# A change to a kernel

A Trainium2 kernel in raw Bass. Each change is traced through the code before it is run; then its result is given, and at the end why.

## The inputs

From the reference program:

~~~python
kernel_name = 'mk_flamingo_gated_d1_seqx_r4_4a680b'
~~~

The reference program's inputs, by name, type and shape:

~~~text
x: float32 [16, 256, 256]
ctx_1024: float32 [16, 256, 256]
g_xattn: float32 [1]
g_ffn: float32 [1]
L0_xattn_Wq: float32 [256, 256]
L0_xattn_bq: float32 [256]
L0_xattn_Wk: float32 [256, 256]
L0_xattn_bk: float32 [256]
L0_xattn_Wv: float32 [256, 256]
L0_xattn_bv: float32 [256]
L0_xattn_Wo: float32 [256, 256]
L0_xattn_bo: float32 [256]
L0_ffn_w_gate: float32 [768, 256]
L0_ffn_w_up: float32 [768, 256]
L0_ffn_w_down: float32 [256, 768]
~~~

## The kernel

This version passes the check below. Parts that the changes do not touch are left out, as marked.

~~~python
from contextlib import ExitStack
import concourse.bass as bass
from concourse import mybir
ALU = mybir.AluOpType
ACT = mybir.ActivationFunctionType
AX = mybir.AxisListType
F32 = mybir.dt.float32
F16 = mybir.dt.float16
I16 = mybir.dt.int16
I32 = mybir.dt.int32
U16 = mybir.dt.uint16
RMAX = bass.bass_isa.ReduceOp.absmax
P = 128
# ... lines 14 to 16 left out
MS = 64.0
HD = 16
NH = 16
PAIRS = NH // 2
QMAX = 32767.0
BLOCK = 32
LEVELS = 65536.0
def attention(nc, t, x, ctx, out):
# ... lines 25 to 33 stand in the diff
    ov = out.rearrange("b (p t) d -> b p t d", t=KT)
    rec_dram = nc.dram_tensor("rec_dram", (2, 4, 4 * S), F32, kind="Internal").ap()
    with ExitStack() as es:
        def sb(name, shape, dt):
            return es.enter_context(nc.sbuf_tensor(name, shape, dt))
        def pb(name, shape, dt):
            return es.enter_context(nc.psum_tensor(name, shape, dt))
        def sem(name):
            return es.enter_context(nc.semaphore(name))
        ident = sb("ident", [P, P], F32)
        wfall = sb("wfall", [P, 3, 2, D], F32)
        wf = {n: wfall[:, i] for i, n in enumerate("qkv")}
        wh = {n: sb("wh_" + n, [P, 2, D], F16) for n in "qkv"}
        wl = {n: sb("wl_" + n, [P, 2, D], F16) for n in "qkv"}
        wof = sb("wof", [P, 2, D], F32)
        woh = sb("woh", [P, 2, D], F16)
        wol = sb("wol", [P, 2, D], F16)
# ... lines 51 to 54 left out
        bo = sb("bo", [P, D], F32)
        tbo = sb("tbo", [P, D], F32)
# ... lines 57 to 61 left out
        xt = sb("xt", [P, 3, KT, D], F32)
        ct = sb("ct", [P, 2, 2, S], F32)
        xn = sb("xn", [P, KT, D], F32)
# ... lines 65 to 68 left out
        xh = sb("xh", [P, 2, S], F16)
        xl = sb("xl", [P, 2, S], F16)
        ch = sb("ch", [P, 2, S], F16)
        cl = sb("cl", [P, 2, S], F16)
        qk = sb("qk", [P, 4, 2, S], F16)
        kst = sb("kst", [97, 3, PAIRS, S], F16)
        qst = sb("qst", [97, 3, 2, PAIRS, S], F16)
# ... lines 76 to 79 left out
        ot = sb("ot", [P, 2, 2, 2, S], F32)
        den = sb("den", [P, 32], F32)
        rec = sb("rec", [P, 32], F32)
        recb = sb("recb", [P, 2, S], F32)
        at = sb("at", [P, 2, 2, S], F32)
        ah = sb("ah", [P, 2, S], F16)
        al = sb("al", [P, 2, S], F16)
        xr = sb("xr", [P, 2, KT, D], F32)
        xb = sb("xb", [P, KT, D], F32)
        y = sb("y", [P, KT, D], F32)
# ... lines 90 to 93 left out
        lmaxs = sb("lmaxs", [P, NB], F32)
        lmax = sb("lmax", [P, 1], F32)
        F = t["w_gate"].shape[0]
        NW = F * D // P
# ... lines 98 to 109 left out
        misc = [pb(f"misc{i}", [P, 2, S], F32) for i in range(2)]
        ident_set = sem("ident_set")
        vt_set = sem("vt_set")
        ones_set = sem("ones_set")
# ... lines 114 to 124 left out
        bias_scaled = sem("bias_scaled")
        gate_done = sem("gate_done")
        gate_scaled = sem("gate_scaled")
# ... lines 128 to 148 left out
        xt_done = sem("xt_done")
        xh_done = sem("xh_done")
        xl_done = sem("xl_done")
        ch_done = sem("ch_done")
        cl_done = sem("cl_done")
        q_done = sem("q_done")
        qh_done = sem("qh_done")
        ql_done = sem("ql_done")
        k_done = sem("k_done")
        kh_done = sem("kh_done")
        kl_done = sem("kl_done")
        v_done = sem("v_done")
        v_taken = sem("v_taken")
        stack_loaded = [sem(f"stack_loaded{i}") for i in range(2)]
# ... lines 163 to 165 left out
        top_done = [sem(f"top_done{i}") for i in range(2)]
# ... lines 167 to 171 left out
        den_loaded = sem("den_loaded")
        rec_done = sem("rec_done")
        rec_written = sem("rec_written")
        rec_loaded = sem("rec_loaded")
        packed = [sem(f"packed{i}") for i in range(2)]
        at_done = sem("at_done")
        ah_done = sem("ah_done")
        al_done = sem("al_done")
        xr_loaded = [sem(f"xr_loaded{i}") for i in range(2)]
        xb_done = sem("xb_done")
        o_done = sem("o_done")
        y_done = sem("y_done")
        y_stored = sem("y_stored")
        stats2_done = sem("stats2_done")
        mv2_done = sem("mv2_done")
        ve2_done = sem("ve2_done")
        rstd2_done = sem("rstd2_done")
        ln_done = sem("ln_done")
# ... lines 190 to 208 stand in the diff
            def load_x(b):
                if b >= 3:
                    sp.wait_ge(xn_ready, b - 2)
                sp.dma_start(xt[:, b % 3], xv[b]).then_inc(x_loaded[b % 3], 16)
            def load_c(b):
                if b >= 2:
                    sp.wait_ge(cl_done, b - 1)
                    sp.wait_ge(ch_done, b - 1)
                sp.dma_start(ct[:, b % 2], cv[b]).then_inc(c_loaded[b % 2], 16)
            def load_weights(i):
                name, cols = (("w_gate", D), ("w_up", D), ("w_down", F))[i]
                sp.dma_start(wn[i].rearrange("p (f d) -> p f d", d=cols),
                             t[name].rearrange("(f p) d -> p f d", p=P)).then_inc(wn_loaded[i], 16)
            def stack_q(b):
                n = b % 3
                sp.wait_ge(ql_done, b + 1)
                if b >= 3:
                    sp.wait_ge(st_done, UNITS * (b - 2))
                sp.wait_ge(qst_zeroed, min(b + 1, 3))
                for r in range(2):
                    for d, i in enumerate((0, 0, 1)):
                        lo = 32 * d + r
                        sp.dma_start(qst[lo:lo + 31:2, n, r].rearrange("p j q -> p (j q)"),
                                     qk[r:P:2, i].rearrange("p h q -> p (h q)")).then_inc(stack_loaded[b % 2], 16)
            def stack_k(b):
                n = b % 3
                sp.wait_ge(kl_done, b + 1)
                for d, i in enumerate((2, 3, 2)):
                    sp.dma_start(kst[32 * d:32 * d + 32, n].rearrange("p j q -> p (j q)"),
                                 qk[:, i].rearrange("p h q -> p (h q)")).then_inc(stack_loaded[b % 2], 16)
            def load_tops(b, hf):
                sp.wait_ge(top_done[hf], b + 1)
                for r in range(2):
                    sp.dma_start(qst[96:97, b % 3, r, QA * hf:QA * hf + QA, :], mrow[QA * r:QA * r + QA, hf, :]
                                 ).then_inc(top_loaded[hf], 16)
            load_x(0)
            for n in "qkv":
                sp.dma_start(wf[n], t["w" + n].rearrange("(t p) e -> p t e", p=P)).then_inc(w_loaded, 16)
            load_c(0)
            load_x(1)
            sp.dma_start(bqk[:, 0, :], t["bq"]).then_inc(b_loaded, 16)
            sp.dma_start(bqk[:, 1, :], t["bk"]).then_inc(b_loaded, 16)
            load_c(1)
            load_weights(0)
            sp.dma_start(gx[:], t["gx"].rearrange("(o d) -> o d", o=1).broadcast_to((P, 1))).then_inc(g_loaded, 16)
            sp.dma_start(gf[:], t["gf"].rearrange("(o d) -> o d", o=1).broadcast_to((P, 1))).then_inc(g_loaded, 16)
            sp.dma_start(bo[:], t["bo"].rearrange("(o d) -> o d", o=1).broadcast_to((P, D))).then_inc(bo_loaded, 16)
# ... lines 256 to 265 stand in the diff
                    sp.wait_ge(ot_taken, 2 * b + 2)
# ... lines 267 to 273 stand in the diff
                    if b >= 2:
                        sp.wait_ge(at_done, b - 1)
# ... lines 276 to 282 stand in the diff
                    sp.dma_start(recb[:].rearrange("p u q -> p (u q)"),
                                 rec_dram[b % 2].rearrange("c (v o w) -> (c v) o w", v=2, o=1).broadcast_to((8, HD, 2 * S))
                                 ).then_inc(rec_loaded, 16)
# ... lines 286 to 300 stand in the diff
                if g == PREP[2] - 20:
                    sp.wait_ge(w_low, 1)
                    load_weights(2)
            sp.wait_ge(y_stored, 16 * NB)
        @block.tensor
        def _(pe):
# ... lines 307 to 322 left out
            def turn_weights(i, k):
# ... lines 324 to 329 left out
                for f in range(6):
                    if i < 2:
                        at0 = f * D + half_ * P
# ... lines 333 to 336 left out
            def values(b, u):
# ... lines 338 to 340 left out
                if u == 0:
                    pe.wait_ge(v_taken, b + 1)
# ... lines 343 to 350 left out
            for g in STEPS:
                it, j = divmod(g, PAIRS)
                if 0 <= it + 1 < NB:
                    b = it + 1
                    if j == 0:
                        pe.wait_ge(stack_loaded[b % 2], 144 * (b // 2 + 1))
                    for tt in range(KT):
# ... lines 358 to 360 left out
                        for r in range(2):
                            mm = nc.tensor.matmul(s_ps[tt][:, r, :], qst[0:96, b % 3, r, j, tt * P:(tt + 1) * P],
                                                  kst[0:96, b % 3, j, :], start=True, stop=True)
                        mm.then_inc(s_done, 1)
                if 0 <= it < NB:
                    b = it
                    if g == 0:
                        pe.wait_ge(ones_set, 1)
# ... lines 369 to 373 left out
                    for kt in range(KT):
# ... lines 375 to 377 left out
                        nc.tensor.matmul(st_ps[u % 3][:], kst[:, b % 3, j, kt * P:(kt + 1) * P],
                                         qst[:, b % 3, :, j, :], start=True, stop=True).then_inc(st_done, 1)
                if (b := batch(g, V)) is not None:
                    pe.wait_ge(kl_done, before(g, K))
                    pe.wait_ge(v_taken, b)
                    pe.wait_ge(cl_done, b + 1)
                    pe.wait_ge(weights_low, 3)
                    to = bank(g)
                    for tt in range(KT):
                        mm = split_product(to[:, tt, :], lambda k: ch[:, k, tt * P:(tt + 1) * P],
# ... lines 388 to 394 stand in the diff
                    pe.wait_ge(wo_low, 1)
                    to = bank(g)
                    for tt in range(KT):
                        mm = split_product(to[:, tt, :], lambda k: ah[:, k, tt * P:(tt + 1) * P],
                                           lambda k: al[:, k, tt * P:(tt + 1) * P],
                                           lambda k: woh[:, k, :], lambda k: wol[:, k, :])
                    mm.then_inc(o_done, 1)
                if (b := batch(g, Q)) is not None:
                    pe.wait_ge(y_done, before(g, PROJ))
                    pe.wait_ge(ql_done, b)
                    pe.wait_ge(xl_done, b + 1)
                    pe.wait_ge(weights_low, 3)
                    project(bank(g), "q", xh, xl, q_done)
                if (b := batch(g, K)) is not None:
                    pe.wait_ge(top_done[0], before(g, TOP0))
                    pe.wait_ge(kl_done, b)
                    pe.wait_ge(cl_done, b + 1)
                    project(bank(g), "k", ch, cl, k_done)
                if g == -12:
                    pe.wait_ge(bv_spread, 1)
                    pe.wait_ge(wo_loaded, 32)
                    for u in range(2):
                        mm = nc.tensor.matmul(pv_ps[:, 0, :], bvw[:, u, :], wof[:, u, :], start=u == 0, stop=u == 1)
                    mm.then_inc(bvo_done, 1)
                if (b := batch(g, 2)) is not None:
                    if b == 0:
                        pe.wait_ge(gate_scaled, 2)
                        pe.wait_ge(vt_set, 2)
                    values(b, 0)
                if (b := batch(g, 4)) is not None:
                    values(b, 1)
                if (b := batch(g, 6)) is not None:
                    values(b, 2)
                if (b := batch(g, 8)) is not None:
                    values(b, 3)
                if (b := batch(g, TURN)) is not None:
                    pe.wait_ge(top_done[1], before(g, TOP1))
                    pe.wait_ge(xl_done, b)
                    pe.wait_ge(xn_ready, b + 1)
                    to = bank(g)
                    for d in range(2):
                        for tt in range(KT):
                            mm = nc.tensor.transpose(to[:, d, tt * P:(tt + 1) * P], xn[:, tt, d * P:(d + 1) * P], ident[:])
                    mm.then_inc(xt_done, 1)
                if (b := batch(g, TOP0)) is not None:
                    pe.wait_ge(xl_done, before(g, TURN))
                    pe.wait_ge(max_done, UNITS * b + UNITS // 2)
                    turn_tops(b, 0, bank(g))
                if (b := batch(g, TOP1)) is not None:
                    pe.wait_ge(ql_done, before(g, Q))
                    pe.wait_ge(max_done, UNITS * b + UNITS)
                    turn_tops(b, 1, bank(g))
                for i in range(3):
                    if g in (PREP[i] + 5, PREP[i] + 6):
                        if i == 0:
                            pe.wait_ge(ident16_set, 1)
                        else:
                            pe.wait_ge(max_done, UNITS * NB)
                        for k in range(2):
                            turn_weights(i, 2 * (g - PREP[i] - 5) + k)
        @block.scalar
        def _(act):
            def high(i, frm, done):
                for e in range(2):
                    op = nc.scalar.activation(qk[:, 2 * i, e, :], frm[:, e, :], ACT.Identity, bias=bqk_s[:, i, e:e + 1])
                op.then_inc(done, 1)
            def take(b, v):
                act.wait_ge(pv_done, 4 * b + 2 * v + 2)
                if b >= 2:
                    act.wait_ge(at_done, b - 1)
                nc.scalar.copy(ot[:, b % 2, v], pv_ps[:]).then_inc(ot_taken, 1)
            def tops(b, hf):
                act.wait_ge(top_turned[hf], b + 1)
                if b:
                    act.wait_ge(top_loaded[hf], 32 * b)
                frm = bank(PAIRS * b + (TOP0, TOP1)[hf])
                nc.scalar.activation(mrow[:, hf, :], frm[0:8, 0, :], ACT.Copy, scale=1.0 / MS).then_inc(top_done[hf], 1)
            def keep_weights(i, k):
                act.wait_ge(w_turned, 4 * i + k + 1)
                part, half_ = k // 2, k % 2
                frm = (s_ps if i else st_ps)[k % 2][:].rearrange("p a b -> p (a b)").bitcast(F16)[:, 0:F]
                if i < 2:
                    dst = t[("wgt", "wut")[i]][:, part, half_]
                else:
                    dst = t["wdt"][:, part, 3 * half_:3 * half_ + 3].rearrange("p f d -> p (f d)")
                nc.scalar.copy(dst, frm).then_inc(w_kept, 1)
            act.wait_ge(w_loaded, 48)
            for n in "qkv":
# ... lines 483 to 488 stand in the diff
                        act.wait_ge(pv_done, 4 * b + j // 2 - 1)
                    for kt in range(KT):
                        u = UNITS * b + KT * j + kt
# ... lines 492 to 505 stand in the diff
                    act.wait_ge(vt_set, 2)
# ... lines 507 to 531 stand in the diff
                if g == -13:
                    act.wait_ge(g_loaded, 32)
                    nc.scalar.activation(tg[:], gx[:], ACT.Tanh).then_inc(gate_done, 1)
                    nc.scalar.activation(t["tgf"][:], gf[:], ACT.Tanh).then_inc(gate_done, 1)
                    act.wait_ge(wo_loaded, 32)
                    nc.scalar.activation(woh[:], wof[:], ACT.Copy, scale=WS).then_inc(wo_high, 1)
                for i in range(3):
                    if g == PREP[i] + 3:
# ... lines 540 to 542 left out
                        nc.scalar.copy(wq[:, i % 2, 0], wn[i]).then_inc(w_high, 1)
                    if g in (PREP[i] + 5, PREP[i] + 6):
                        for k in range(2):
                            keep_weights(i, 2 * (g - PREP[i] - 5) + k)
        @block.vector
        def _(dve):
            def normal_stats(b):
                dve.wait_ge(x_loaded[b % 3], 16 * (b // 3 + 1))
                for tt in range(KT):
                    nc.vector.bn_stats(stats[:, tt, :], xt[:, b % 3, tt, :]).then_inc(stats_done, 1)
                if b:
                    dve.wait_ge(xn_ready, b)
                dve.wait_ge(stats_done, KT * (b + 1))
                for tt in range(KT):
                    nc.vector.bn_aggr(mv[:, tt, :], stats[:, tt, :]).then_inc(mv_done, 1)
            def blocks(a):
                return a.rearrange("p (k w) -> p k w", w=BLOCK)
            def wide(a):
                return a[:].rearrange("p (k o) -> p k o", o=1).broadcast_to((P, NBLK, BLOCK))
            def block_scales(i):
# ... lines 563 to 565 left out
                nc.vector.tensor_scalar(bs[:], bm[:], 1.0 / 7.0, 1e-12, ALU.mult, ALU.max).then_inc(blk_scaled, 1)
                dve.wait_ge(blk_scaled, 2 * i + 1)
                nc.vector.reciprocal(bi[:], bs[:]).then_inc(blk_inv, 1)
                nc.vector.tensor_scalar(bf[:], bs[:], FS, None, ALU.mult).then_inc(blk_scaled, 1)
            def to_integers(i):
                dve.wait_ge(blk_inv, i + 1)
                nc.vector.tensor_tensor(blocks(wi[:]), blocks(wn[i]), wide(bi), ALU.mult).then_inc(w_int, 1)
                dve.wait_ge(w_int, i + 1)
                nc.vector.tensor_scalar(wi[:], wi[:], 7.0, -8.0, ALU.min, ALU.max).then_inc(w_clipped, 1)
            def from_integers(i):
                dve.wait_ge(w_clipped, i + 1)
                dve.wait_ge(blk_scaled, 2 * i + 2)
                nc.vector.tensor_tensor(blocks(wn[i]), blocks(wi[:]), wide(bf), ALU.mult).then_inc(w_real, 1)
            def low_weights(i):
                dve.wait_ge(w_high, i + 1)
                nc.vector.tensor_tensor(wq[:, i % 2, 1], wn[i], wq[:, i % 2, 0], ALU.subtract).then_inc(w_low, 1)
            def low(i, frm, done):
                for e in range(2):
                    op = nc.vector.scalar_tensor_tensor(out=qk[:, 2 * i + 1, e, :], in0=frm[:, e, :],
                                                        scalar=bqk_s[:, i, e:e + 1], in1=qk[:, 2 * i, e, :],
                                                        op0=ALU.add, op1=ALU.subtract)
                op.then_inc(done, 1)
            nc.vector.memset(half[:], -0.5).then_inc(half_set, 1)
            nc.vector.memset(qst[:, 1].rearrange("p r j q -> p (r j q)").bitcast(I32), 0).then_inc(qst_zeroed, 1)
            normal_stats(0)
            dve.wait_ge(rstd_done, 1)
            for tt in range(KT):
                op = nc.vector.tensor_scalar(xn[:, tt, :], xt[:, 0, tt, :], mv[:, tt, 0:1], rstd[:, tt:tt + 1],
                                             ALU.subtract, ALU.mult)
            op.then_inc(xn_ready, 1)
            nc.vector.memset(qst[:, 2].rearrange("p r j q -> p (r j q)").bitcast(I32), 0).then_inc(qst_zeroed, 1)
            for n, m in zip("qkv", range(3)):
                dve.wait_ge(weights_high, m + 1)
                nc.vector.scalar_tensor_tensor(out=wl[n][:], in0=wf[n][:], scalar=WS, in1=wh[n][:],
                                               op0=ALU.mult, op1=ALU.subtract).then_inc(weights_low, 1)
            dve.wait_ge(b_loaded, 32)
            nc.vector.tensor_scalar(bqk_s[:], bqk[:], WS, None, ALU.mult).then_inc(bias_scaled, 1)
            dve.wait_ge(bias_scaled, 1)
            for g in STEPS:
                it, j = divmod(g, PAIRS)
                if 0 <= it + 1 < NB:
                    b = it + 1
                    for tt in range(KT):
                        dve.wait_ge(s_done, UNITS * b + KT * j + tt + 1)
# ... lines 610 to 660 stand in the diff
                                          ).then_inc(bv_spread, 1)
                    dve.wait_ge(ident_set, 2)
                    nc.vector.tensor_copy(t["ident16"][:], ident[:]).then_inc(ident16_set, 1)
                if g == -10:
                    dve.wait_ge(gate_done, 1)
                    nc.vector.tensor_scalar(tgs[:], tg[:], 1.0 / WS, None, ALU.mult).then_inc(gate_scaled, 1)
                    dve.wait_ge(bvo_done, 1)
                    dve.wait_ge(bo_loaded, 16)
                    nc.vector.tensor_tensor(tbo[:], pv_ps[:, 0, :], bo[:], ALU.add).then_inc(gate_scaled, 1)
                    dve.wait_ge(gate_scaled, 2)
                    nc.vector.tensor_scalar(tbo[:], tbo[:], tg[:, 0:1], None, ALU.mult).then_inc(gate_scaled, 1)
                    dve.wait_ge(wo_high, 1)
                    nc.vector.scalar_tensor_tensor(out=wol[:], in0=wof[:], scalar=WS, in1=woh[:], op0=ALU.mult,
                                                   op1=ALU.subtract).then_inc(wo_low, 1)
                for i in range(3):
                    if g == PREP[i]:
                        block_scales(i)
                    if g == PREP[i] + 1:
                        to_integers(i)
                    if g == PREP[i] + 2:
                        from_integers(i)
                    if g == PREP[i] + 4:
                        low_weights(i)
            dve.wait_ge(lnmax_done, NB)
            nc.vector.tensor_reduce(lmax[:], lmaxs[:], AX.X, ALU.max).then_inc(lmax_done, 1)
        @block.gpsimd
        def _(pool):
            def root(var, eps_out, out_, first, second, b):
                nc.gpsimd.tensor_scalar(eps_out[:], var, EPS, 1.0, ALU.add, ALU.mult).then_inc(first, 1)
                pool.wait_ge(first, b + 1)
                nc.gpsimd.tensor_tensor(out_[:], eps_out[:], half[:], ALU.pow).then_inc(second, 1)
            def normalise(b):
                pool.wait_ge(mv_done, KT * (b + 1))
                root(mv[:, :, 1], ve, rstd, ve_done, rstd_done, b)
                if b:
                    pool.wait_ge(rstd_done, b + 1)
                    pool.wait_ge(xt_done, b)
                    for tt in range(KT):
                        op = nc.gpsimd.tensor_scalar(xn[:, tt, :], xt[:, b % 3, tt, :], mv[:, tt, 0:1],
                                                     rstd[:, tt:tt + 1], ALU.subtract, ALU.mult)
                    op.then_inc(xn_ready, 1)
            nc.gpsimd.memset(ident[:], 0.0).then_inc(ident_set, 1)
            pool.wait_ge(ident_set, 1)
            nc.gpsimd.affine_select(out=ident[:], in_=ident[:], compare_op=ALU.not_equal, fill=1.0, base=0,
                                    pattern=[[-1, P]], channel_multiplier=1).then_inc(ident_set, 1)
            nc.gpsimd.memset(qst[:, 0].rearrange("p r j q -> p (r j q)").bitcast(I32), 0).then_inc(qst_zeroed, 1)
            pool.wait_ge(half_set, 1)
            normalise(0)
            nc.gpsimd.memset(vt[:, :, :, :, HD:32], 0.0).then_inc(vt_set, 1)
# ... lines 710 to 723 stand in the diff
                        pool.wait_ge(rstd2_done, b + 1)
# ... lines 725 to 743 stand in the diff
                    pool.wait_ge(ones_set, 1)
            pool.wait_ge(lmax_done, 1)
            nc.gpsimd.partition_all_reduce(t["lmaxall"][:], lmax[:], P, RMAX).then_inc(all_done, 1)
            pool.wait_ge(all_done, 1)
def feed_forward(nc, t, out):
    NB, S, D = out.shape
    F = t["w_gate"].shape[0]
    KT = S // P
    DT = D // P
    FT = F // P
    CB = 2
    CW = CB * S
    NC = NB // CB
    PR = FT // 2
    ov = out.rearrange("b (p t) d -> b p t d", t=KT)
    with ExitStack() as es:
# ... lines 760 to 770 left out
        ps = es.enter_context(nc.psum_tensor("pairs", [P, 4, 2, CW], F32))
        xi = h3[:].rearrange("p d f w -> p (d f w)")[:, 0:2 * CB * KT * D].bitcast(I16).rearrange(
# ... lines 773 to 829 left out
        def _(pe):
            def turn(c, d):
                pe.wait_ge(x_int, c + 1)
                bank = ps[:, 3, d].bitcast(F16)
                for e in range(DT):
                    for k in range(CB * KT):
                        mm = nc.tensor.transpose(bank[:, e * CW + k * P:e * CW + (k + 1) * P],
# ... lines 837 to 868 left out
            def down(c, d):
                for b in range(CB):
                    pe.wait_ge(h3_done, CB * c + b + 1)
                    pe.wait_ge(z_done, CB * c + b + 1)
                    for tt in range(KT):
                        tok = (b * KT + tt) * P
                        terms = [(l, h, f) for l, h in ((0, 0), (0, 1), (1, 0)) for f in range(FT)]
                        for n, (l, h, f) in enumerate(terms):
# ... lines 877 to 882 left out
                            mm = nc.tensor.matmul(ps[:, 2 + d, b, tt * D:(tt + 1) * D], lh, wdt[:, h, f, :],
# ... lines 884 to 888 left out
        def _(act):
            act.sem_inc(g_kept, PR)
            act.sem_inc(qu_done, PR)
            def high(c, d):
                act.wait_ge(xt_turned, c + 1)
                nc.scalar.copy(xq[:, 0, c], ps[:, 3, d].bitcast(I16).rearrange("p (e w) -> p e w", e=DT)
                               ).then_inc(xt_high, 1)
            high(0, 0)
            def keep(c, d):
                if ahead(c, 1):
                    high(c + 1, 1 - d)
                for p in range(PR):
                    act.wait_ge(g_done, held(act, PR * c + p + 1))
                    nc.scalar.copy(gb[:, c, 2 * p:2 * p + 2, :], ps[:, p]).then_inc(g_kept, 1)
# ... lines 903 to 940 left out
            def last(c, d):
                for b in range(CB):
# ... lines 943 to 947 left out
                    nc.scalar.copy(h3[:, d, :, tok], ib[:, d, :, tok]).then_inc(h3_done, 1)
            rounds(nc.scalar, 0, NC - 1, last)
        @block.vector
        def _(dve):
# ... lines 952 to 956 left out
            def scale(m, unit, imm, s, k):
                linked(nc.vector.tensor_scalar(col(TMP), m, unit, imm / QMAX, ALU.mult, ALU.mult))
                linked(nc.vector.tensor_scalar(col(s), col(TMP), 1e-12, None, ALU.max))
                linked(nc.vector.reciprocal(col(TMP), col(s)))
                linked(nc.vector.tensor_scalar(col(k), col(TMP), unit, imm, ALU.mult, ALU.mult))
# ... lines 962 to 966 left out
            linked(nc.vector.tensor_scalar(col(SX), t["lmaxall"][:], 1.0 / QMAX, 1e-12, ALU.mult, ALU.max))
            linked(nc.vector.reciprocal(col(KX), col(SX)))
            def integers(c, d):
                nc.vector.tensor_scalar(xi[:, d].rearrange("p b t e -> p b (t e)"), words[:, bass.ds(CB * c, CB)],
                                        col(KX), None, ALU.mult).then_inc(x_int, 1)
            def low(c, d):
                dve.wait_ge(xt_high, c + 1)
                nc.vector.tensor_tensor(xq[:, 1, c], ps[:, 3, d].bitcast(I16).rearrange("p (e w) -> p e w", e=DT),
                                        xq[:, 0, c], ALU.subtract).then_inc(xt_low, 1)
# ... lines 976 to 979 left out
            low(0, 0)
            dve.wait_ge(xt_turned, 1)
            integers(2, 0)
            def gate_max(c, d):
                if ahead(c, 1):
                    low(c + 1, 1 - d)
# ... lines 986 to 1001 left out
            def gated(c, d):
                dve.wait_ge(sq_done, c + 1)
                for p in range(PR + 1):
                    if p < PR:
                        nc.vector.tensor_tensor(gb[:, c, 2 * p:2 * p + 2], ia[:, d, 2 * p:2 * p + 2],
                                                ib[:, d, 2 * p:2 * p + 2].bitcast(U16), ALU.mult).then_inc(p2_done, 1)
# ... lines 1008 to 1027 left out
            def products(c, d):
                for p in range(PR + 1):
                    if p < PR:
                        dve.wait_ge(q2_done, PR * c + p + 1)
                        dve.wait_ge(qu_done, PR * c + p + 1 + PR)
                        nc.vector.tensor_tensor(gb[:, c, 2 * p:2 * p + 2], ia[:, d, 2 * p:2 * p + 2],
                                                ib[:, d, 2 * p:2 * p + 2], ALU.mult).then_inc(p3_done, 1)
# ... lines 1035 to 1041 left out
            nc.vector.tensor_tensor(col(KD), col(S2), col(SU), ALU.mult).then_inc(p3_max, 1)
# ... lines 1043 to 1045 left out
            linked(nc.vector.tensor_scalar(col(KD), col(S3), t["tgf"][:, 0:1], 1.0 / FS, ALU.mult, ALU.mult))
            def last_low(c, d):
                for b in range(CB):
# ... lines 1049 to 1051 left out
                    nc.vector.tensor_tensor(ia[:, d, :, tok].bitcast(F16), ib[:, d, :, tok], h3[:, d, :, tok],
                                            ALU.subtract).then_inc(l3_done, 1)
            def residual(c, d):
                for b in range(CB):
                    dve.wait_ge(y_loaded[d], 8 * (c - d) + 16)
                    dve.wait_ge(d_done, CB * c + b + 1 + 2 * CB)
                    nc.vector.scalar_tensor_tensor(out=yb[:, d, b, :], in0=ps[:, 2 + d, b, :], scalar=col(KD),
                                                   in1=yb[:, d, b, :], op0=ALU.mult, op1=ALU.add).then_inc(z_done, 1)
# ... lines 1060 to 1068 left out
        def _(pool):
# ... lines 1070 to 1074 left out
            def body(c, d):
                pool.wait_ge(z_stored[d], held(pool, 8 * CB * (c - d) + 16))
                pool.dma_start(yb[:, d], ov[bass.ds(CB * c, CB)].rearrange("b p t d -> p b (t d)")
# ... lines 1078 to 1080 left out
        def _(sp):
            def body(c, d):
                for b in range(CB):
                    sp.wait_ge(z_done, held(sp, CB * c + b + 1 + 2 * CB))
                    sp.dma_start(ov[CB * c + b], yb[:, d, b].rearrange("p (t d) -> p t d", t=KT)
# ... lines 1086 to 1089 left out
            for d in range(2):
                sp.wait_ge(z_stored[d], held(sp, 16 * NB // 2 + 16))
def build(nc, a, out):
    NB, S, D = out.shape
    F = a["w_gate"].shape[0]
    with ExitStack() as es:
        def sb(name, shape, dt):
            a[name] = es.enter_context(nc.sbuf_tensor(name, shape, dt))
        sb("lnall", [P, NB, S // P * D], F32)
# ... lines 1099 to 1101 left out
        sb("wgt", [P, 2, D // P, F], F16)
        sb("wut", [P, 2, D // P, F], F16)
        sb("wdt", [P, 2, F // P, D], F16)
# ... lines 1105 to 1135 left out
~~~

## The check

Each version is built for the chip and then run in the instruction-level simulator with its race detector on. The run must end, and the outputs must be finite and agree with the reference within bounds. A version can fail by a data race, a semaphore race, a deadlock, NaN or inf, wrong values, a read of memory that it has not written, or a refusal by the build. The simulator fills memory that was never written with NaN and refuses most reads of bytes that still belong to an earlier tile.

## Change 1, to the kernel above

~~~diff
--- before.py
+++ after.py
@@ -25,9 +25,9 @@
     NB, S, D = x.shape
     KT = S // P
     UNITS = PAIRS * KT
-    STEPS = range(-44, PAIRS * NB + 34)
+    STEPS = range(-40, PAIRS * NB + 31)
     QA = 4
-    TURN, Q, K, V, TOP0, TOP1, PROJ = -22, -19, -17, -15, -4, 0, 27
+    TURN, Q, K, V, TOP0, TOP1, PROJ = -18, -15, -13, -11, -4, 0, 23
     PREP = (-15, PAIRS * (NB - 1), PAIRS * (NB - 1) + 5)
     xv = x.rearrange("b (p t) d -> b p t d", t=KT)
     cv = ctx.rearrange("b (k p) s -> b p k s", p=P)
@@ -190,19 +190,13 @@
         lnmax_done = sem("lnmax_done")
         lmax_done = sem("lmax_done")
         all_done = sem("all_done")
-        def late(b):
-            return -6 if b >= NB - 2 else 0
         def batch(g, off):
             b, rest = divmod(g - off, PAIRS)
             return b if rest == 0 and 0 <= b < NB else None
-        def ending(g, off):
-            for b in range(NB):
-                if g == PAIRS * b + off + late(b):
-                    return b
         def before(g, off):
             return min(max(-(-(g - off) // PAIRS), 0), NB)
         def bank(g):
-            return misc[(7 * (g // PAIRS) + (0, 1, 2, 3, 4, 5, 5, 6)[g % PAIRS]) % 2]
+            return misc[(7 * (g // PAIRS) + (0, 1, 1, 2, 3, 4, 5, 6)[g % PAIRS]) % 2]
         block = es.enter_context(nc.Block())
         @block.sync
         def _(sp):
@@ -256,10 +250,11 @@
             sp.dma_start(wof[:], t["wo"]).then_inc(wo_loaded, 16)
             sp.dma_start(bvc[:], t["bv"]).then_inc(wo_loaded, 16)
             for g in STEPS:
-                if (b := batch(g, -32)) is not None and b >= 2:
-                    load_c(b)
-                if (b := batch(g, -15)) is not None:
-                    stack_k(b)
+                if (b := batch(g, -40)) is not None and b >= 2:
+                    load_x(b)
+                if (b := batch(g, 24)) is not None:
+                    sp.wait_ge(y_done, b + 1)
+                    sp.dma_start(ov[b], y[:]).then_inc(y_stored, 16)
                 if (b := batch(g, 1)) is not None:
                     load_tops(b, 1)
                 if (b := batch(g, 10)) is not None:
@@ -267,7 +262,15 @@
                     if b:
                         sp.wait_ge(rec_done, b)
                     sp.dma_start(den[:], ot[HD:P:32, b % 2].rearrange("p v u q -> p (v u q)")).then_inc(den_loaded, 16)
-                if (b := batch(g, 11)) is not None:
+                if (b := batch(g, -13)) is not None:
+                    stack_q(b)
+                if (b := batch(g, -28)) is not None and b >= 2:
+                    load_c(b)
+                if (b := batch(g, -11)) is not None:
+                    stack_k(b)
+                if (b := batch(g, -3)) is not None:
+                    load_tops(b, 0)
+                if (b := batch(g, 14)) is not None:
                     sp.wait_ge(rec_done, b + 1)
                     sp.dma_start(rec_dram[b % 2].rearrange("c (g w) -> (c g) w", w=32), rec[:]).then_inc(rec_written, 16)
                     sp.wait_ge(den_loaded, 16 * (b + 1))
@@ -276,7 +279,6 @@
                     for c in range(4):
                         sp.dma_start(ot[32 * c + HD:32 * c + 32, b % 2, 0], ot[32 * c:32 * c + HD, b % 2, 1]
                                      ).then_inc(packed[b % 2], 16)
-                if (b := batch(g, 12)) is not None:
                     sp.wait_ge(rec_written, 16 * (b + 1))
                     if b:
                         sp.wait_ge(at_done, b)
@@ -286,15 +288,6 @@
                     if b >= 2:
                         sp.wait_ge(xb_done, b - 1)
                     sp.dma_start(xr[:, b % 2], xv[b]).then_inc(xr_loaded[b % 2], 16)
-                if (b := batch(g, -44)) is not None and b >= 2:
-                    load_x(b)
-                if (b := ending(g, 28)) is not None:
-                    sp.wait_ge(y_done, b + 1)
-                    sp.dma_start(ov[b], y[:]).then_inc(y_stored, 16)
-                if (b := batch(g, -3)) is not None:
-                    load_tops(b, 0)
-                if (b := batch(g, -17)) is not None:
-                    stack_q(b)
                 if g == PREP[1] - 20:
                     sp.wait_ge(weights_low, 3)
                     load_weights(1)
@@ -388,7 +381,7 @@
                                            lambda k: cl[:, k, tt * P:(tt + 1) * P],
                                            lambda k: wh["v"][:, k, :], lambda k: wl["v"][:, k, :])
                     mm.then_inc(v_done, 1)
-                if (b := ending(g, PROJ)) is not None:
+                if (b := batch(g, PROJ)) is not None:
                     pe.wait_ge(v_taken, before(g, V))
                     pe.wait_ge(y_done, b)
                     pe.wait_ge(al_done, b + 1)
@@ -483,6 +476,23 @@
                 nc.scalar.activation(wh[n][:], wf[n][:], ACT.Copy, scale=WS).then_inc(weights_high, 1)
             for g in STEPS:
                 it, j = divmod(g, PAIRS)
+                if (b := batch(g, -3)) is not None:
+                    tops(b, 0)
+                if (b := batch(g, 1)) is not None:
+                    tops(b, 1)
+                if (b := batch(g, -14)) is not None:
+                    act.wait_ge(q_done, b + 1)
+                    if b:
+                        act.wait_ge(stack_loaded[(b - 1) % 2], 144 * ((b - 1) // 2 + 1))
+                    act.wait_ge(bias_scaled, 1)
+                    high(0, bank(PAIRS * b + Q), qh_done)
+                if (b := batch(g, -12)) is not None:
+                    act.wait_ge(k_done, b + 1)
+                    high(1, bank(PAIRS * b + K), kh_done)
+                if (b := batch(g, -17)) is not None:
+                    act.wait_ge(xt_done, b + 1)
+                    act.wait_ge(q_done, b)
+                    nc.scalar.copy(xh[:], bank(PAIRS * b + TURN)[:]).then_inc(xh_done, 1)
                 if 0 <= it < NB:
                     b = it
                     if j % 2 == 0 and 4 * b + j // 2 >= 2:
@@ -492,14 +502,11 @@
                         act.wait_ge(st_done, u + 1)
                         nc.scalar.activation(pt[:, (j // 2) % 2, j % 2, kt], st_ps[u % 3][:], ACT.Exp,
                                              scale=1.0 / (WS * WS * HD ** 0.5)).then_inc(exp_done, 1)
-                if (b := batch(g, -16)) is not None:
-                    act.wait_ge(k_done, b + 1)
-                    high(1, bank(PAIRS * b + K), kh_done)
-                if (b := batch(g, 1)) is not None:
-                    tops(b, 1)
+                if (b := batch(g, 5)) is not None:
+                    take(b, 0)
                 if (b := batch(g, 9)) is not None:
                     take(b, 1)
-                if (b := batch(g, -14)) is not None:
+                if (b := batch(g, -10)) is not None:
                     act.wait_ge(v_done, b + 1)
                     if b >= 3:
                         act.wait_ge(pv_done, 4 * (b - 2))
@@ -507,25 +514,11 @@
                     frm = bank(PAIRS * b + V)
                     nc.scalar.activation(vt[:, b % 3, :, :, 0:HD], frm[:].rearrange("p t (h j) -> p t h j", j=HD),
                                          ACT.Copy, scale=1.0 / WS).then_inc(v_taken, 1)
-                if (b := batch(g, -21)) is not None:
-                    act.wait_ge(xt_done, b + 1)
-                    act.wait_ge(q_done, b)
-                    nc.scalar.copy(xh[:], bank(PAIRS * b + TURN)[:]).then_inc(xh_done, 1)
-                if (b := batch(g, -20)) is not None:
+                if (b := batch(g, -16)) is not None:
                     act.wait_ge(c_loaded[b % 2], 16 * (b // 2 + 1))
                     act.wait_ge(v_done, b)
                     nc.scalar.copy(ch[:], ct[:, b % 2]).then_inc(ch_done, 1)
-                if (b := batch(g, 5)) is not None:
-                    take(b, 0)
-                if (b := batch(g, -3)) is not None:
-                    tops(b, 0)
-                if (b := batch(g, -18)) is not None:
-                    act.wait_ge(q_done, b + 1)
-                    if b:
-                        act.wait_ge(stack_loaded[(b - 1) % 2], 144 * ((b - 1) // 2 + 1))
-                    act.wait_ge(bias_scaled, 1)
-                    high(0, bank(PAIRS * b + Q), qh_done)
-                if (b := ending(g, 23)) is not None:
+                if (b := batch(g, 20)) is not None:
                     act.wait_ge(at_done, b + 1)
                     act.wait_ge(o_done, b)
                     nc.scalar.copy(ah[:], at[:, b % 2]).then_inc(ah_done, 1)
@@ -610,51 +603,51 @@
                         lo = 8 * (j // QA) + j % QA
                         nc.vector.tensor_reduce(negm[:, b % 2, tt, lo:lo + 5:4], s_ps[tt][:], AX.X, ALU.max, negate=True
                                                 ).then_inc(max_done, 1)
-                if (b := batch(g, -16)) is not None:
-                    dve.wait_ge(kh_done, b + 1)
-                    low(1, bank(PAIRS * b + K), kl_done)
-                if (b := ending(g, 25)) is not None:
-                    dve.wait_ge(ah_done, b + 1)
-                    dve.wait_ge(o_done, b)
-                    nc.vector.tensor_tensor(al[:], at[:, b % 2], ah[:], ALU.subtract).then_inc(al_done, 1)
-                if (b := batch(g, 11)) is not None:
-                    dve.wait_ge(den_loaded, 16 * (b + 1))
-                    if b:
-                        dve.wait_ge(rec_written, 16 * b)
-                    nc.vector.reciprocal(rec[:], den[:]).then_inc(rec_done, 1)
-                if (b := batch(g, -21)) is not None:
-                    dve.wait_ge(xh_done, b + 1)
-                    nc.vector.tensor_tensor(xl[:], bank(PAIRS * b + TURN)[:], xh[:], ALU.subtract).then_inc(xl_done, 1)
-                if (b := ending(g, 28)) is not None:
+                if (b := batch(g, 24)) is not None:
                     dve.wait_ge(o_done, b + 1)
                     dve.wait_ge(xb_done, b + 1)
                     if b:
                         dve.wait_ge(y_stored, 16 * b)
                         dve.wait_ge(ln_done, KT * b)
-                    frm = bank(PAIRS * b + PROJ + late(b))
+                    frm = bank(PAIRS * b + PROJ)
                     nc.vector.scalar_tensor_tensor(out=y[:], in0=frm[:], scalar=tgs[:, 0:1], in1=xb[:],
                                                    op0=ALU.mult, op1=ALU.add).then_inc(y_done, 1)
-                if (b := ending(g, 29)) is not None:
+                if (b := batch(g, 25)) is not None:
                     dve.wait_ge(y_done, b + 1)
                     for tt in range(KT):
                         nc.vector.bn_stats(stats2[:, tt, :], y[:, tt, :]).then_inc(stats2_done, 1)
                     dve.wait_ge(stats2_done, KT * (b + 1))
                     for tt in range(KT):
                         nc.vector.bn_aggr(mv2[:, tt, :], stats2[:, tt, :]).then_inc(mv2_done, 1)
-                if (b := ending(g, 30)) is not None and b >= NB - 2:
+                if (b := batch(g, -14)) is not None:
+                    dve.wait_ge(qh_done, b + 1)
+                    low(0, bank(PAIRS * b + Q), ql_done)
+                if (b := batch(g, 26)) is not None and b >= NB - 2:
                     dve.wait_ge(rstd2_done, b + 1)
                     for tt in range(KT):
                         nc.vector.tensor_scalar(t["lnall"][:, b, tt * D:(tt + 1) * D], y[:, tt, :], mv2[:, tt, 0:1],
                                                 rstd2[:, tt:tt + 1], ALU.subtract, ALU.mult).then_inc(ln_done, 1)
-                if (b := ending(g, 34)) is not None:
+                if (b := batch(g, -29)) is not None and b:
+                    normal_stats(b)
+                if (b := batch(g, -12)) is not None:
+                    dve.wait_ge(kh_done, b + 1)
+                    low(1, bank(PAIRS * b + K), kl_done)
+                if (b := batch(g, 12)) is not None:
+                    dve.wait_ge(den_loaded, 16 * (b + 1))
+                    if b:
+                        dve.wait_ge(rec_written, 16 * b)
+                    nc.vector.reciprocal(rec[:], den[:]).then_inc(rec_done, 1)
+                if (b := batch(g, 21)) is not None:
+                    dve.wait_ge(ah_done, b + 1)
+                    dve.wait_ge(o_done, b)
+                    nc.vector.tensor_tensor(al[:], at[:, b % 2], ah[:], ALU.subtract).then_inc(al_done, 1)
+                if (b := batch(g, 30)) is not None:
                     dve.wait_ge(ln_done, KT * (b + 1))
                     nc.vector.tensor_reduce(lmaxs[:, b:b + 1], t["lnall"][:, b, :], AX.X, ALU.max,
                                             apply_absolute_value=True).then_inc(lnmax_done, 1)
-                if (b := batch(g, -18)) is not None:
-                    dve.wait_ge(qh_done, b + 1)
-                    low(0, bank(PAIRS * b + Q), ql_done)
-                if (b := batch(g, -33)) is not None and b:
-                    normal_stats(b)
+                if (b := batch(g, -17)) is not None:
+                    dve.wait_ge(xh_done, b + 1)
+                    nc.vector.tensor_tensor(xl[:], bank(PAIRS * b + TURN)[:], xh[:], ALU.subtract).then_inc(xl_done, 1)
                 if g == -14:
                     dve.wait_ge(wo_loaded, 32)
                     nc.vector.tensor_copy(bvw[:], bvc[:].rearrange("p (u o) -> p u o", o=1).broadcast_to((P, 2, P))
@@ -710,14 +703,18 @@
             pool.wait_ge(vt_set, 1)
             nc.gpsimd.memset(vt[:, :, :, :, HD:HD + 1], 1.0).then_inc(vt_set, 1)
             for g in STEPS:
-                if (b := ending(g, 26)) is not None:
-                    if b == 0:
-                        pool.wait_ge(gate_scaled, 3)
-                    pool.wait_ge(xr_loaded[b % 2], 16 * (b // 2 + 1))
-                    pool.wait_ge(y_done, b)
-                    nc.gpsimd.tensor_tensor(xb[:], xr[:, b % 2], tbo[:].rearrange("p (o d) -> p o d", o=1).broadcast_to((P, KT, D)),
-                                            ALU.add).then_inc(xb_done, 1)
-                if (b := ending(g, 30)) is not None:
+                if (b := batch(g, -15)) is not None:
+                    pool.wait_ge(ch_done, b + 1)
+                    if b:
+                        pool.wait_ge(v_done, b)
+                    nc.gpsimd.tensor_tensor(cl[:], ct[:, b % 2], ch[:], ALU.subtract).then_inc(cl_done, 1)
+                if (b := batch(g, 18)) is not None:
+                    pool.wait_ge(rec_loaded, 16 * (b + 1))
+                    pool.wait_ge(packed[b % 2], 64 * (b // 2 + 1))
+                    if b >= 2:
+                        pool.wait_ge(al_done, b - 1)
+                    nc.gpsimd.tensor_tensor(at[:, b % 2], ot[:, b % 2, 0], recb[:], ALU.mult).then_inc(at_done, 1)
+                if (b := batch(g, 26)) is not None:
                     pool.wait_ge(mv2_done, KT * (b + 1))
                     root(mv2[:, :, 1], ve2, rstd2, ve2_done, rstd2_done, b)
                     if b < NB - 2:
@@ -725,19 +722,15 @@
                         for tt in range(KT):
                             nc.gpsimd.tensor_scalar(t["lnall"][:, b, tt * D:(tt + 1) * D], y[:, tt, :], mv2[:, tt, 0:1],
                                                     rstd2[:, tt:tt + 1], ALU.subtract, ALU.mult).then_inc(ln_done, 1)
-                if (b := batch(g, -29)) is not None and b:
+                if (b := batch(g, -28)) is not None and b:
                     normalise(b)
-                if (b := batch(g, -19)) is not None:
-                    pool.wait_ge(ch_done, b + 1)
-                    if b:
-                        pool.wait_ge(v_done, b)
-                    nc.gpsimd.tensor_tensor(cl[:], ct[:, b % 2], ch[:], ALU.subtract).then_inc(cl_done, 1)
-                if (b := batch(g, 16)) is not None:
-                    pool.wait_ge(rec_loaded, 16 * (b + 1))
-                    pool.wait_ge(packed[b % 2], 64 * (b // 2 + 1))
-                    if b >= 2:
-                        pool.wait_ge(al_done, b - 1)
-                    nc.gpsimd.tensor_tensor(at[:, b % 2], ot[:, b % 2, 0], recb[:], ALU.mult).then_inc(at_done, 1)
+                if (b := batch(g, 22)) is not None:
+                    if b == 0:
+                        pool.wait_ge(gate_scaled, 3)
+                    pool.wait_ge(xr_loaded[b % 2], 16 * (b // 2 + 1))
+                    pool.wait_ge(y_done, b)
+                    nc.gpsimd.tensor_tensor(xb[:], xr[:, b % 2], tbo[:].rearrange("p (o d) -> p o d", o=1).broadcast_to((P, KT, D)),
+                                            ALU.add).then_inc(xb_done, 1)
                 if g == -11:
                     pool.wait_ge(cl_done, 2)
                     nc.gpsimd.memset(kst[96:97], MS).then_inc(ones_set, 1)
~~~

### Trace

1. The diff, hunk by hunk.
 - `STEPS` becomes `range(-40, PAIRS * NB + 31)`. `TURN, Q, K, V, PROJ` become -18, -15, -13, -11, 23. TOP0, TOP1 and `PREP` keep their values.
 - `late` and `ending` go. The `bank` table becomes `(0, 1, 1, 2, 3, 4, 5, 6)`, which touches the two PSUM tensors `misc`.
 - sync: the blocks are reordered. load_x at -40, load_c at -28, stack_q at -13, stack_k at -11, store of `y` at 24, and the rec/pack/recb/xr group merged at 14.
 - PE: PROJ uses `batch`.
 - scalar: tops, high(0) at -14, high(1) at -12, xh at -17, v at -10, ch at -16, ah at 20.
 - vector: y at 24, stats2 at 25, low(0) at -14, low(1) at -12, rec at 12, al at 21, xl at -17, normal_stats at -29.
 - gpsimd: `cl` moves from -19 to -15, `at` from 16 to 18, `normalise` from -29 to -28, `xb` to 22, ve2 to 26. The block `if g == -11` stays as context.

2. Range of steps. The earliest loop offsets are load_x(2) at 16-40 = -24, normal_stats(1) at 8-29 = -21, normalise(1) at 8-28 = -20 and TURN 0 at -18, all inside -40. The latest is 30 with b = NB-1, which gives 8NB+22, and PREP[2]+6 = 8NB+3. Both lie below 8NB+31, so no batch is dropped.

3. Bank table. By residue of g mod 8: TOP1 r=0 (0), Q r=1 (1), K r=3 (2), TOP0 r=4 (3), V r=5 (4), TURN r=6 (5), PROJ r=7 (6). Seven uses per period alternate between the two banks. Producer and readers use the same expression, for example `bank(PAIRS * b + Q)`, so every reader finds its producer's bank.

4. Are the release waits on PE still the right ones? Each writer must wait for the readers of the use two places earlier. Q over PROJ has `y_done`, V over K has `kl_done`, PROJ over V has `v_taken`: these match. K now follows TOP1 but waits `top_done[0]`. TOP0 follows Q but waits `xl_done`. TURN follows TOP0 but waits `top_done[1]`. TOP1 follows TURN but waits `ql_done`. These four need cover from elsewhere.
 - TOP0 waits `max_done` 16b+8, emitted by vector in step 8b-5, after low(0) of step 8b-6 in that engine's queue. The Trainium skill's page on PSUM calls the VectorE queue strict FIFO, and `op.then_inc(done, 1)` on only the last of two ops already relies on in-order completion. This is covered on that footing.
 - TURN of b=2 at g=-2 has bank index -7+5 = -2; TOP0 of b=0 at g=-4 has -7+3 = -4. That is the same `misc[0]`. The reader is scalar's `tops(0, 0)` at step -3. PE waits `top_done[1]` for 0, `xl_done` 2 and `xn_ready` 3, none of which follows that read. This is an unordered pair if execution reaches g=-2.
 - TOP1 of b=0 at g=0 uses the bank of TURN 2, which vector's `xl` reads at the end of step -1. `max_done` 16 is emitted before that read. This is a second unordered pair, also late.

5. Are there such pairs earlier, in the prologue? TURN 0 is index -16 (bank 0), Q 0 is -13 (bank 1), K 0 is -12 (bank 0), V 0 is -10 (bank 0), TURN 1 is -9 (bank 1), Q 1 is -6 (bank 0).
 - K 0 over TURN 0: Q 0 already waited `xl_done` 1.
 - V 0 over K 0: `kl_done` 1.
 - TURN 1 over Q 0: V 0's `kl_done` 1 comes from low(1) at step -12, after low(0) at step -14 on vector.
 - Q 1 over V 0: `xl_done` 2 follows `xh_done` 2, which scalar issues at step -9 after the v copy at step -10.
 No unordered pair appears before g=-5.

6. Sync order. `rec` is stored at 14 behind `rec_done` from vector step 12, which waits `den_loaded` from sync step 10. `y` is stored at 24 behind `y_done` from vector step 24, fed by PROJ at 23. stack_q(b) waits `ql_done`, from step 8b-14, before step 8b-13. stack_k waits `kl_done`, from step 8b-12, before 8b-11. No cycle shows among these.

7. The gpsimd queue, in its own order, near the start. Does each wait there find its increments ahead of it?
 - `normalise(0)` precedes the loop. `normalise(1)` falls at g=8-28=-20 and waits `xt_done` 1 from TURN 0 at PE step -18. PE needs nothing from gpsimd before that except `xn_ready` 1, which vector supplies. Good.
 - `cl` for b=0: `batch(g, -15)` gives g=-15. It waits `ch_done` 1 from scalar step -16, then increments `cl_done` to 1.
 - `normalise(2)` falls at g=16-28=-12 and waits `xt_done` 2 from TURN 1 at PE step -10. PE reaches it with `cl_done` 1 for K 0 and V 0. Good.
 - At g=-11: `batch(-11, -15)` divides 4 by 8, remainder 4, so no `cl` is issued there.
 - The unchanged block then runs: `if g == -11:` `pool.wait_ge(cl_done, 2)`.

8. Who can bring `cl_done` to 2? The printed increment is `nc.gpsimd.tensor_tensor(cl[:], ct[:, b % 2], ch[:], ALU.subtract).then_inc(cl_done, 1)`, once per batch, on this same queue. The b=1 instance is issued at g=8-15=-7, four steps after the wait. Before the change the offset -19 put b=0 at -19 and b=1 at 8-19=-11, ahead of the g == -11 block in the same step, so the value 2 was reachable. The gpsimd loop stands complete between the context and the diff, so no other `cl` hides in it. The queue is in order, so the wait blocks the increment that it needs.

9. Consequence elsewhere. PE reaches K of b=1 at g=8-13=-5 and executes `pe.wait_ge(cl_done, b + 1)`, that is 2, and stops. `ones_set`, which PE needs at g=0, never rises either. Scalar and vector run dry behind PE. The two pairs of step 4 lie at g=-2 and g=0 on PE, after g=-5, so neither is executed.

10. Weighing. The self-wait of gpsimd at g=-11 on a value that its own step -7 produces is certain on every schedule. The PSUM pairs of step 4 rank second because PE cannot get there. No new operand or allocation suggests a build refusal ahead of it. The forecast is a hang: `cl_done` stays at 1 with gpsimd waiting for 2.

Verdict before the run: it deadlocks (chance of passing: 2 in 100).

### Result

The version deadlocked.

~~~text
DeadlockException: Deadlock detected!
simulate(): machine quiescent with 53 timeline(s) still parked — deadlock:
  core 0 I-4091: parked on SemWait { wait: SyncWait { sync_type: semaphore, id: 151, ant_name: Some("k_done"), wait_mode: sem_ge_imm, wait_value: Some(2), wait_reg: None }, receive_overhead_ns: 8 }
  core 0 I-5279: parked on SemWait { wait: SyncWait { sync_type: semaphore, id: 158, ant_name: Some("s_done"), wait_mode: sem_ge_imm, wait_value: Some(9), wait_reg: None }, receive_overhead_ns: 7 }
[cut]
~~~

## Trying a fix

Steps 7 to 9 found it. The message's `k_done` 2 (scalar, g=-4) and `s_done` 9 (vector, b=0, j=4, g=-4) both wait behind PE's stop at g=-5; the list is cut. The `ones_set` block must follow `cl` of b=1; step 4's four bank waits are mended too.

~~~diff
--- before.py
+++ after.py
@@ -400,5 +400,5 @@
                     project(bank(g), "q", xh, xl, q_done)
                 if (b := batch(g, K)) is not None:
-                    pe.wait_ge(top_done[0], before(g, TOP0))
+                    pe.wait_ge(top_done[1], before(g, TOP1))
                     pe.wait_ge(kl_done, b)
                     pe.wait_ge(cl_done, b + 1)
@@ -422,5 +422,5 @@
                     values(b, 3)
                 if (b := batch(g, TURN)) is not None:
-                    pe.wait_ge(top_done[1], before(g, TOP1))
+                    pe.wait_ge(top_done[0], before(g, TOP0))
                     pe.wait_ge(xl_done, b)
                     pe.wait_ge(xn_ready, b + 1)
@@ -431,9 +431,9 @@
                     mm.then_inc(xt_done, 1)
                 if (b := batch(g, TOP0)) is not None:
-                    pe.wait_ge(xl_done, before(g, TURN))
+                    pe.wait_ge(ql_done, before(g, Q))
                     pe.wait_ge(max_done, UNITS * b + UNITS // 2)
                     turn_tops(b, 0, bank(g))
                 if (b := batch(g, TOP1)) is not None:
-                    pe.wait_ge(ql_done, before(g, Q))
+                    pe.wait_ge(xl_done, before(g, TURN))
                     pe.wait_ge(max_done, UNITS * b + UNITS)
                     turn_tops(b, 1, bank(g))
@@ -732,5 +732,5 @@
                     nc.gpsimd.tensor_tensor(xb[:], xr[:, b % 2], tbo[:].rearrange("p (o d) -> p o d", o=1).broadcast_to((P, KT, D)),
                                             ALU.add).then_inc(xb_done, 1)
-                if g == -11:
+                if g == -7:
                     pool.wait_ge(cl_done, 2)
                     nc.gpsimd.memset(kst[96:97], MS).then_inc(ones_set, 1)
~~~

At g=-7 `cl` of b=1 precedes the block, so `cl_done` 2 is reachable and `ones_set` rises before g=0. K, TURN, TOP0 and TOP1 now wait for the readers two bank uses back, all issued in earlier steps, so no new cycle appears. The last batches lack TURN; there TOP1 over TOP0 likely rests on a `top_loaded` wait in left-out lines. That and other hidden ordering faults are the remaining risk. Chance of passing: 85 in 100.

The patched version passed the check.

The run confirms that the check passes with `if g == -7:` and the four exchanged bank waits together; no run tested either part alone, and the patched version was not run on a chip. The patch cures the fault. It gives up four steps of earliness for the `kst[96:97]` fill, which still precedes PE's wait at g=0. That TOP1 over TOP0 rests on `top_loaded` in the last batches was a guess at left-out lines.

## Why change 1 failed

The deciding rule comes from the code and from the Trainium skill's page on PSUM, where the GpSimd queue is strict FIFO; a wait that only a later instruction on that queue can satisfy would hang a chip too.

The trace in hindsight. The forecast of a hang was right. Steps 7 and 8 decided it, and step 9's stop of PE at g=-5 matches both printed waits.

Step 7 is wrong that PE needs nothing else from gpsimd before TURN 0: the transposes read `ident`, which gpsimd fills, and vector's `xn_ready` 1 waits for `rstd_done` 1 from gpsimd's `normalise(0)`. Both stand before the loop on that queue, so the forecast is not harmed. Step 4 says "These four need cover from elsewhere" but follows three; K over TOP1, first at g=3, is not followed there, and this run did not reach it.

The first result does not settle step 4's two pairs, since PE stops earlier. The patched version orders both: TURN at g=-2 waits `top_done[0]` for `before(-2, -4)` = 1, and TOP1 at g=0 waits `xl_done` for `before(0, -18)` = 3. K at g=3 waits `top_done[1]` for `before(3, 0)` = 1. No run had the moved block without these waits, so none shows what the pairs alone would have done.

To carry over. When step offsets of a software pipeline are shifted, check every block pinned to a fixed step, such as `if g == -11:`: where its own queue produces the semaphore value it waits for, that increment must still come earlier on the queue.
